# A change to a kernel

A Trainium2 kernel in raw Bass. Each change is traced through the code before it is run; then its result is given, and at the end why.

## The inputs

From the reference program:

~~~python
kernel_name = 'mk_gnn_resnorm_d1_gnn_r8_9e3543'
~~~

The reference program's inputs, by name, type and shape:

~~~text
x: float32 [384, 1024]
src: int32 [6144]
dst: int32 [6144]
edge_type_5: int32 [6144]
L0_gnn_edge_type_weights: float32 [4]
L0_gnn_wq: float32 [1024, 1024]
L0_gnn_bq: float32 [1024]
L0_gnn_wk: float32 [1024, 1024]
L0_gnn_bk: float32 [1024]
L0_gnn_wv: float32 [1024, 1024]
L0_gnn_bv: float32 [1024]
L0_gnn_wiq: float32 [1024, 1024]
L0_gnn_biq: float32 [1024]
L0_gnn_wik: float32 [1024, 1024]
L0_gnn_bik: float32 [1024]
L0_gnn_wiv: float32 [1024, 1024]
L0_gnn_biv: float32 [1024]
L0_gnn_wo: float32 [1024, 1024]
L0_gnn_bo: float32 [1024]
~~~

## The kernel

This version passes the check below. Parts that the changes do not touch are left out, as marked.

~~~python
from contextlib import ExitStack
import concourse.bass as bass
import numpy as np
from concourse import mybir
F32 = mybir.dt.float32
F32R = mybir.dt.float32r
BF16 = mybir.dt.bfloat16
FP16 = mybir.dt.float16
I32 = mybir.dt.int32
ACT = mybir.ActivationFunctionType
ALU = mybir.AluOpType
AX_X = mybir.AxisListType.X
ds = bass.ds
P = 128
N = 384
NT = N // P
F = 1024
KT = F // P
HEADS = 16
D = F // HEADS
PAIRS = HEADS // 2
HALF = 512
ETYPES = 4
LN_EPS = 1e-5
E = 6144
CHUNKS = E // P
GC = 8
GROUPS = CHUNKS // GC
GE = GC * P
PACK = 8
DH = N // PACK
RING = 4
L1_TILES = 3 * KT
IV_TILE = L1_TILES
PAIR_TILE = IV_TILE + KT
WO_TILE = PAIR_TILE + 2 * PAIRS
TILES = WO_TILE + KT
LAST_TILES = TILES - RING
SCORE_PLACES = (3, 4, 5)
TRANSPOSES_FROM, VALUES_FROM = 2, 5
LEAD = 2
POOL_COLS = 832
FIRST_TILES, FIRST_COLS = LEAD + RING, 448
WARM_UP = 16
HALVES = (slice(0, HALF), slice(HALF, F))
V2_PIECES = [[(2 * n + h, HALVES[h]) for h in range(2)] for n in range(NT)]
OUT_PIECES = [[(6, HALVES[0]), (7, HALVES[1])], [(0, HALVES[0]), (1, HALVES[1])],
              [(2, HALVES[0]), (3, slice(HALF, F - HALF // 2)), (4, slice(F - HALF // 2, F))]]
NEG = -3.0e38
SCALE = 1.0 / 8.0
BITS = slice(0, DH)
CODES = slice(DH, 2 * DH)
def pool_cols(t):
    if isinstance(t, int) and t == 1:
        return slice(HALF, HALF + HALF // 2)
    return slice(0, FIRST_COLS if isinstance(t, int) and t < FIRST_TILES else POOL_COLS)
def gnn_layer(nc, x_t, x_rows, weights, bias_cols, bias_rows, edge_weights, edge_cols, edge_rows,
              key_rows, src_rows, out):
    with ExitStack() as ctx:
        def sb(name, shape, dt):
            return ctx.enter_context(nc.sbuf_tensor(name, shape, dt))
        def sem(name):
            return ctx.enter_context(nc.semaphore(name))
        x_hi, x_lo = sb("x_hi", [P, KT, N], F32R), sb("x_lo", [P, KT, N], F32R)
        att_hi, att_lo = x_hi, x_lo
        h_hi, h_lo = sb("h_hi", [P, L1_TILES, N], F32R), sb("h_lo", [P, L1_TILES, N], F32R)
        V0 = 2 * KT
        q_high, k_parts = h_hi[:, V0:V0 + 4, :], h_lo[:, V0:V0 + 4, :]
        q_low = h_hi[:, V0 + 7, :], h_lo[:, V0 + 7, :]
        pt_hi, pt_lo = h_hi[:, V0 + 4:V0 + 7, :], h_lo[:, V0 + 4:V0 + 7, :]
        w_raw = sb("w_raw", [P, RING, F], F32)
# ... lines 72 to 74 left out
        EVEN_HIGH, EVEN_LOW, ODD_LOW, ODD_HIGH, ZERO, ODD_AGAIN = range(6)
# ... lines 76 to 88 left out
        def w_part(t, s, cols):
            if isinstance(t, int) and t >= LAST_TILES:
                place = slice((t - LAST_TILES) * F + cols.start, (t - LAST_TILES) * F + cols.stop)
                return h_hi_flat[:, place], h_lo_flat[:, place]
            return w_hi[:, s, cols], w_lo[:, s, cols]
        def x_raw(k):
            return v2_flat[:, N * k:N * (k + 1)]
        v2_16 = v2_flat.bitcast(BF16)
        node_hot = v2_16[:, 0:NT * GE].rearrange("p (t e) -> p t e", t=NT)
# ... lines 98 to 135 left out
        bank = [ctx.enter_context(nc.psum_tensor(f"bank{i}", [P, HALF], F32)) for i in range(8)]
        acc = bank[6:8]
        score_bank = [bank[i] for i in (0, 1, 2, 3, 0, 1)]
        def pt_bank(a, g):
            if isinstance(a, int) and a == PAIRS - 1:
                return bank[(2, 3)[g % 2]]
            return bank[(0, 2, 3)[g % 3]]
        out_bank = [bank[i] for i in (4, 5)]
        gather_ps = bank[5][:, 0:GC * DH].rearrange("p (c d) -> p c d", c=GC)
        scatter_ps, last_scatter_ps = (b[:, 0:NT * 2 * DH].rearrange("p (t d) -> p t d", t=NT)
                                       for b in (bank[4], acc[1]))
        def v_pair(a):
            return v2[:, :, ds(a * P, P)].rearrange("p n (h d) -> p n h d", h=2)
        def v_slots(par, first, last):
            step = last - first
            return vp[:, par, :, :].rearrange("p n (z d) -> p n z d", z=6)[:, :, first:last + 1:step, :]
        raw_loaded = [sem(f"raw_loaded{s}") for s in range(RING)]
        x_loaded = [sem(f"x_loaded{s}") for s in range(KT)]
# ... lines 154 to 159 left out
        x_hi_done, x_lo_done = sem("x_hi_done"), sem("x_lo_done")
        w_hi_done, w_lo_dve, w_lo_pool = sem("w_hi_done"), sem("w_lo_dve"), sem("w_lo_pool")
        q_doubled = sem("q_doubled")
        first_half_hi, first_half_lo = sem("first_half_hi"), sem("first_half_lo")
# ... lines 164 to 184 left out
            sem(n) for n in ("y_ready", "var_ready", "std_ready", "rstd_ready", "out_act", "out_dve"))
        stored = sem("stored")
        dve_step = sem("dve_step")
        act_step = sem("act_step")
        pool_step = sem("pool_step")
        block = ctx.enter_context(nc.Block())
        @block.sync
        def _(sp):
            def first_tile(s):
                sp.dma_start(w_raw[:, s, :], weights[s, :, :]).then_inc(raw_loaded[s], 16)
            def load_tile(t, s):
                sp.wait_ge(w_hi_done, t - RING + 1)
                sp.wait_ge(w_lo_dve, t - RING + 1)
                sp.wait_ge(w_lo_pool, t - RING + 1)
                sp.dma_start(w_raw[:, s, :], weights[ds(t, 1), :, :].rearrange("a p n -> (a p) n"))\
                  .then_inc(raw_loaded[s], 16)
            def load_rows(g, slot):
                sp.dma_start(keyb[:, slot, :], key_rows[ds(g, 1), :].to_broadcast([P, GE]))\
                  .then_inc(rows_loaded, 16)
                sp.dma_start(srcb[:, slot, :], src_rows[ds(g, 1), :].to_broadcast([P, GE]))\
                  .then_inc(rows_loaded, 16)
            first_tile(0)
            for k in range(KT):
                sp.dma_start(x_raw(k), x_t[:, k, :]).then_inc(x_loaded[k], 16)
            first_tile(1)
            sp.dma_start(bcol[:, :], bias_cols).then_inc(small_loaded, 16)
            sp.dma_start(ew[:, :], edge_weights.to_broadcast([P, ETYPES])).then_inc(small_loaded, 16)
            sp.wait_ge(edge_prep, 1)
            sp.dma_start(key_rows.rearrange("g (c e) -> (g c) e", e=P), er_key[:, :]).then_inc(scratch_stored, 16)
            sp.dma_start(src_rows.rearrange("g (c e) -> (g c) e", e=P), er_src[:, :]).then_inc(scratch_stored, 16)
            first_tile(2)
            sp.wait_ge(scratch_stored, 32)
            load_rows(0, 0)
            first_tile(3)
            with sp.Fori(1, GROUPS) as g:
                for s in range(RING):
                    load_tile(RING * g + s, s)
                    if s == 1:
                        sp.wait_ge(rows_loaded, 32 * g)
                        sp.wait_ge(mov_ready, g)
                        load_rows(g, ds(g % 2, 1))
            sp.dma_start(row[:, :], bias_rows[0:1, :].to_broadcast([P, F])).then_inc(biv_loaded, 16)
            with sp.Fori(GROUPS, TILES // RING) as g:
                for s in range(RING):
                    load_tile(RING * g + s, s)
            for n in range(NT):
                for h, half in enumerate(HALVES):
                    if n < NT - 1:
                        sp.wait_ge(out_act, 2 * n + h + 1)
                    else:
                        sp.wait_ge((out_dve, out_act)[h], (1, 2 * n + 1)[h])
                    sp.dma_start(out[n * P:(n + 1) * P, half], res[:, n, half]).then_inc(stored, 16)
            sp.wait_ge(stored, 16 * 2 * NT)
        @block.gpsimd
        def _(pool):
# ... lines 240 to 246 left out
            nc.gpsimd.affine_select(out=ident[:, :], in_=ident[:, :], compare_op=ALU.not_equal, fill=1.0, base=0,
                                    pattern=[[1, P]], channel_multiplier=-1).then_inc(consts, 1)
            def low_part(t, s):
                pool.wait_ge(w_hi_done, t + 1)
                cols = pool_cols(t)
                hi, lo = w_part(t, s, cols)
                nc.gpsimd.tensor_tensor(lo, w_raw[:, s, cols], hi.bitcast(F32), ALU.subtract)\
                    .then_inc(w_lo_pool, 1)
            def v_low(a, par):
                pool.wait_ge(vp_hi_done, a + 1)
                highs, lows = v_slots(par, EVEN_HIGH, ODD_HIGH), v_slots(par, EVEN_LOW, ODD_LOW)
                for n in range(NT):
                    nc.gpsimd.tensor_tensor(lows[:, n, :, :], v_pair(a)[:, n, :, :],
                                            highs[:, n, :, :].bitcast(F32), ALU.subtract)
                nc.gpsimd.tensor_copy(v_slots(par, ODD_AGAIN - 1, ODD_AGAIN)[:, :, 1, :],
                                      highs[:, :, 1, :].bitcast(F32)).then_inc(vp_done, 1)
            def att_low(a):
                pool.wait_ge(att_hi_done, a + 1)
                nc.gpsimd.tensor_tensor(att_lo[:, ds(a, 1), :].rearrange("p a n -> p (a n)"), att_sum,
                                        att_hi[:, ds(a, 1), :].rearrange("p a n -> p (a n)").bitcast(F32),
                                        ALU.subtract).then_inc(att_lo_done, 1)
            for t in range(FIRST_TILES):
                low_part(t, t % RING)
            with pool.Fori(1, PAIR_TILE // RING) as g:
                for s in range(RING):
                    low_part(RING * g + (s + LEAD), (s + LEAD) % RING)
            def step(j, par):
                t = PAIR_TILE + 2 * j
                s0 = (2 * par + LEAD) % RING
                if not (isinstance(j, int) and j == 0):
                    v_low(j - 1, 1 - par)
                low_part(t + LEAD, s0)
                if not (isinstance(j, int) and j < 2):
                    att_low(j - 2)
                low_part(t + LEAD + 1, s0 + 1)
            step(0, 0)
            step(1, 1)
            pool.wait_ge(res_loaded, 16)
            pool.wait_ge(bo_loaded, 16)
            with pool.Fori(1, PAIRS // 2) as jj:
# ... lines 287 to 289 left out
                step(2 * jj + 1, 1)
            assert PAIRS // 2 - 1 == NT
            low_part(WO_TILE + 2, 2)
            v_low(PAIRS - 1, 1)
            low_part(WO_TILE + 3, 3)
            for i in range(RING):
                if i == 1:
                    att_low(PAIRS - 2)
                if i == RING - 1:
                    att_low(PAIRS - 1)
                low_part(LAST_TILES + i, i)
        @block.scalar
        def _(act):
# ... lines 303 to 306 left out
            def high_part(t, s, raws):
                act.wait_ge(raw_loaded[s], 16 * raws)
                nc.scalar.activation(w_part(t, s, slice(0, F))[0], w_raw[:, s, :], ACT.Copy).then_inc(w_hi_done, 1)
            def split(t, s, raws):
                act.wait_ge(tile_done, t - RING + 1)
                high_part(t, s, raws)
# ... lines 313 to 320 left out
            def group(g, first=False):
                for s in range(RING):
                    t = RING * g + s
                    late = first and s < LEAD
                    if not late:
                        high_part(t + LEAD, (s + LEAD) % RING, g + 1 + (s + LEAD) // RING)
                    act.wait_ge(tile_done, t + 1)
                    nc.scalar.activation(h_hi[:, ds(t, 1), :].rearrange("p a n -> p (a n)"), acc[s % 2][:, 0:N],
                                         ACT.Identity, bias=bcol[:, ds(t, 1)]).then_inc(acc_hi, 1)
                    if late:
                        high_part(t + LEAD, s + LEAD, 1)
                    if s == 1:
                        if first:
                            act.wait_ge(x_lo_done, KT)
                            act.wait_ge(consts_dve, 2)
                        else:
                            act.wait_ge(scattered, g)
                    if s in (1, 2):
                        for c in range(GC // 2 * (s - 1), GC // 2 * s):
                            ins = nc.scalar.activation(edge_hot[:, c, :], iota_h[:, :], ACT.Square,
                                                       bias=src_neg[:, ds(GC * g + c, 1)])
                        ins.then_inc(act_step, 1)
                    if s == 3:
                        for c in range(2):
                            act.wait_ge(act_step, 2 * g + 2)
                            part = edge_hot[:, GC // 2 * c:GC // 2 * (c + 1), :]
                            ins = nc.scalar.activation(part, part, ACT.Relu, bias=1.0, scale=-1.0)
                        ins.then_inc(edge_hot_ready, 1)
# ... lines 349 to 355 left out
            nc.scalar.activation(ew_ln[:, :], ew_exp[:, :], ACT.Ln, bias=1.0).then_inc(softplus_ln, 1)
            for t in range(IV_TILE, PAIR_TILE):
                split(t + LEAD, (t + LEAD) % RING, (t + LEAD) // RING + 1)
            def evacuate(t, u, slot, which):
                act.wait_ge(tile_done, t + 1)
                for h in range(2):
                    here = slice(h * D, (h + 1) * D)
                    ins = nc.scalar.activation((q_high, k_parts)[which][here, 2 * slot + h, :],
                                               acc[which][here, 0:N], ACT.Identity, bias=bcol[here, ds(u, 1)])
                ins.then_inc(acc_hi, 1)
            def double(par, h):
                here, there = slice(h * D, (h + 1) * D), slice((1 - h) * D, (2 - h) * D)
                nc.scalar.activation(q_high[there, 2 * par + h, :], q_high[here, 2 * par + h, :].bitcast(F32),
                                     ACT.Copy).then_inc(q_doubled, 1)
            def att_half_out(a, h):
                pe_groups = 2 * NT * a + (NT + NT * h)
                act.wait_ge(pv_done, pe_groups)
                here, there = slice(h * D, (h + 1) * D), slice((1 - h) * D, (2 - h) * D)
                nc.scalar.activation(att_half[here, :], out_bank[h][there, 0:N], ACT.Copy).then_inc(half_done, 1)
            def att_high(a):
                act.wait_ge(sum_done, 2 * a + 2)
                nc.scalar.activation(att_hi[:, ds(a, 1), :].rearrange("p a n -> p (a n)"), att_sum,
                                     ACT.Copy).then_inc(att_hi_done, 1)
            def v_high(a, par):
                nc.scalar.activation(v_slots(par, EVEN_HIGH, ODD_HIGH), v_pair(a), ACT.Copy).then_inc(vp_hi_done, 1)
            def exps(a, tiles=range(2 * NT)):
                for i in tiles:
                    act.wait_ge(masked, 2 * NT * a + (i + 1))
                    nc.scalar.activation(probs[:, i, :], probs[:, i, :], ACT.Exp, bias=neg_max[:, i:i + 1],
                                         scale=-1.0, accum_out=row_sum[:, i:i + 1]).then_inc(exp_done, 1)
            def pt_high(a, groups):
                for g in groups:
                    act.wait_ge(pt_ready, 2 * NT * a + (g + 1))
                    if g >= NT:
                        act.wait_ge(pv_done, 2 * NT * a + (g - NT + 1))
                    nc.scalar.activation(pt_hi[:, g % 3, :], pt_bank(a, g)[:, 0:N], ACT.Copy)\
                        .then_inc(pt_hi_done, 1)
            def step(j, par, first=0):
                t = PAIR_TILE + 2 * j
                a = j - 1
                s0 = (2 * par + LEAD) % RING
                raws = (t + LEAD) // RING + 1 if isinstance(j, int) else first
                attend = not (isinstance(j, int) and j < 1)
                split(t + LEAD, s0, raws)
                if attend:
                    if isinstance(j, int) and a == 0:
                        act.wait_ge(v2_ready, 2 * NT)
                        act.dma_start(res[:, :, :], x_rows).then_inc(res_loaded, 16)
                        act.dma_start(row[:, :], bias_rows[1:2, :].to_broadcast([P, F])).then_inc(bo_loaded, 16)
                    v_high(a, 1 - par)
                    if isinstance(j, int) and j < 2:
                        exps(a)
                    else:
                        att_half_out(a - 1, 1)
                        exps(a)
                if attend:
                    pt_high(a, (0, 1))
                evacuate(t, L1_TILES + 2 * j, par, 0)
                act.wait_ge(acc_hi, L1_TILES + 1 + 2 * j)
                for h in range(2):
                    if attend:
                        pt_high(a, (2 + h,))
                    double(par, h)
                if not (isinstance(j, int) and j < 2):
                    att_high(a - 1)
                if attend:
                    pt_high(a, (4, 5))
                evacuate(t + 1, L1_TILES + 1 + 2 * j, par, 1)
                if attend:
                    att_half_out(a, 0)
                split(t + LEAD + 1, s0 + 1, raws)
            step(0, 0)
            step(1, 1)
            with act.Fori(1, PAIRS // 2) as jj:
                step(2 * jj, 0, first=jj + (PAIR_TILE + LEAD) // RING + 1)
                step(2 * jj + 1, 1, first=jj + (PAIR_TILE + 2 + LEAD) // RING + 1)
            a = PAIRS - 1
            split(WO_TILE + 2, 2, (WO_TILE + 2) // RING + 1)
            v_high(a, 1)
            att_half_out(a - 1, 1)
            exps(a, range(0, 3))
            split(WO_TILE + 3, 3, (WO_TILE + 3) // RING + 1)
            exps(a, range(3, 6))
            act.wait_ge(tile_done, WO_TILE)
            for i in range(RING):
                if i == 1:
# ... lines 442 to 446 left out
                if i == 3:
                    att_half_out(a, 1)
                    att_high(a)
                high_part(LAST_TILES + i, i, LAST_TILES // RING + 1)
                if i == 1:
                    pt_high(a, (2, 3))
            for n in range(NT):
# ... lines 454 to 456 left out
                act.wait_ge(rstd_ready, n + 1)
                for half in HALVES if n < NT - 1 else HALVES[1:]:
                    nc.scalar.activation(res[:, n, half], res[:, n, half], ACT.Identity, bias=shift[:, n:n + 1],
                                         scale=rstd[:, n:n + 1]).then_inc(out_act, 1)
        @block.vector
        def _(dve):
            steps = [0, 0]
            def then_settle(ins):
                steps[1] += 1
                ins.then_inc(dve_step, 1)
                dve.wait_ge(dve_step, steps[0] + steps[1])
            def new_part(before):
                steps[0], steps[1] = before, 0
# ... lines 470 to 475 left out
            nc.vector.scalar_tensor_tensor(out=er_key[:, :], in0=er[:, 0, :], scalar=float(N), in1=er[:, 1, :],
                                           op0=ALU.mult, op1=ALU.add).then_inc(edge_prep, 1)
            def low_part(t, s):
                dve.wait_ge(w_hi_done, t + 1)
                cols = slice(pool_cols(t).stop, F)
                hi, lo = w_part(t, s, cols)
                nc.vector.tensor_tensor(lo, w_raw[:, s, cols], hi.bitcast(F32), ALU.subtract)\
                    .then_inc(w_lo_dve, 1)
            low_part(0, 0)
            for k in range(KT):
                dve.wait_ge(x_hi_done, k + 1)
                nc.vector.tensor_tensor(x_lo[:, k, :], x_raw(k), x_hi[:, k, :].bitcast(F32),
                                        ALU.subtract).then_inc(x_lo_done, 1)
            half = HALVES[0]
            dve.wait_ge(first_half_hi, 1)
            nc.vector.tensor_tensor(w_lo[:, 1, half], w_raw[:, 1, half], w_hi[:, 1, half].bitcast(F32),
                                    ALU.subtract).then_inc(first_half_lo, 1)
            low_part(1, 1)
            src_i, dst_i, typ_i = ec[:, 0, :], ec[:, 1, :], ec[:, 2, :]
            nc.vector.tensor_scalar(src_neg[:, :], src_i, -1.0, None, ALU.mult)
            nc.vector.scalar_tensor_tensor(out=key[:, :], in0=src_i, scalar=float(N), in1=dst_i,
                                           op0=ALU.mult, op1=ALU.add)
            nc.vector.tensor_scalar(dhi[:, :], dst_i, 3, None, ALU.logical_shift_right)
            nc.vector.tensor_scalar(four[:, :], typ_i, 0.0, float(ETYPES), ALU.is_equal, ALU.mult)
            then_settle(nc.vector.tensor_scalar(dlo[:, :], dst_i, PACK - 1, None, ALU.bitwise_and))
            nc.vector.tensor_tensor(bit[:, :], one_i[:, :], dlo[:, :], ALU.logical_shift_left)
            nc.vector.tensor_tensor(code_i[:, :], four[:, :], typ_i, ALU.add)
            then_settle(nc.vector.tensor_scalar(dlo3[:, :], dlo[:, :], 3.0, None, ALU.mult))
            then_settle(nc.vector.tensor_tensor(packed_i[:, :], code_i[:, :], dlo3[:, :], ALU.logical_shift_left))
            nc.vector.tensor_copy(bitf[:, :], bit[:, :])
            nc.vector.tensor_copy(codef[:, :], packed_i[:, :])
# ... lines 507 to 509 left out
            def one_hots_by_node(g, slot, first=False):
                dve.wait_ge(rows_loaded, 32 * g + 32)
                if not first:
                    dve.wait_ge(gathered, g)
                    for t in range(NT):
                        ins = nc.vector.tensor_scalar(node_hot[:, t, :],
                                                      srcb[:, slot, :].rearrange("p a e -> p (a e)"),
                                                      node_f[:, t:t + 1], None, ALU.is_equal)
                    ins.then_inc(node_hot_ready, 1)
                    dve.wait_ge(mov_ready, g + 1)
                nc.vector.tensor_tensor(sel[:, :, :], iota_i[:, None, 0:DH].to_broadcast([P, GC, DH]),
                                        dhi[:, ds(GC * g, GC)].unsqueeze(2).to_broadcast([P, GC, DH]),
                                        ALU.is_equal)
            def count_later(g, slot, chunks):
                for c in chunks:
                    n = GE - P * c
                    dve.wait_ge(dve_step, steps[0] + steps[1] - 2)
                    steps[1] += 1
                    nc.vector.scalar_tensor_tensor(
                        out=unread[:, c % 3, 0:n], in0=keyb[:, slot, P * c:GE].rearrange("p a e -> p (a e)"),
                        scalar=key[:, ds(GC * g + c, 1)], in1=later[:, 0:n],
                        op0=ALU.is_equal, op1=ALU.mult, accum_out=n_later[:, c:c + 1]).then_inc(dve_step, 1)
            def choose(g, first=False):
                mine = ds(GC * g, GC)
                lost = n_later
                if first:
                    dve.wait_ge(dve_step, steps[0] + steps[1])
                else:
                    dve.wait_ge(gathered, g + 1)
                    then_settle(nc.vector.tensor_tensor(picked[:, :, :], gather_ps, sel[:, :, :], ALU.mult))
                    with nc.allow_low_precision(reason="one term of each sum counts, an integer below 256"):
                        then_settle(nc.vector.reduce_sum(occ_i[:, :], picked[:, :, :], axis=AX_X))
                    then_settle(nc.vector.tensor_tensor(hit[:, :], occ_i[:, :], bit[:, mine], ALU.bitwise_and))
                    lost = lose
                    then_settle(nc.vector.tensor_tensor(lost[:, :], hit[:, :], n_later[:, :], ALU.add))
                nc.vector.scalar_tensor_tensor(out=win_bit[:, :], in0=lost[:, :], scalar=0.0, in1=bitf[:, mine],
                                               op0=ALU.is_equal, op1=ALU.mult)
                then_settle(nc.vector.scalar_tensor_tensor(out=win_code[:, :], in0=lost[:, :], scalar=0.0,
                                                           in1=codef[:, mine], op0=ALU.is_equal, op1=ALU.mult))
                nc.vector.tensor_tensor(mov[:, :, BITS], sel[:, :, :],
                                        win_bit[:, :].unsqueeze(2).to_broadcast([P, GC, DH]), ALU.mult)
                nc.vector.tensor_tensor(mov[:, :, CODES], sel[:, :, :],
                                        win_code[:, :].unsqueeze(2).to_broadcast([P, GC, DH]), ALU.mult)\
                    .then_inc(mov_ready, 1)
            def add_to_table(g, sums, cols=slice(0, 2 * DH)):
                dve.wait_ge(scattered, g)
                then_settle(nc.vector.tensor_tensor(table[:, :, cols], sums[:, :, cols], table[:, :, cols],
                                                    ALU.add))
                nc.vector.tensor_copy(table_bits[:, :, :], table[:, :, BITS]).then_inc(table_ready, 1)
            def evacuate(t, s):
                dve.wait_ge(acc_hi, t + 1)
                nc.vector.scalar_tensor_tensor(
                    out=h_lo[:, ds(t, 1), :].rearrange("p a n -> p (a n)"), in0=acc[s % 2][:, 0:N],
                    scalar=bcol[:, ds(t, 1)],
                    in1=h_hi[:, ds(t, 1), :].rearrange("p a n -> p (a n)").bitcast(F32),
                    op0=ALU.add, op1=ALU.subtract).then_inc(acc_free, 1)
            dve.wait_ge(small_loaded, 32)
            def group(g, slot, first=False):
                t = RING * g
                if first:
                    evacuate(t, 0)
                    low_part(t + LEAD, 2)
                    one_hots_by_node(g, slot, first)
                    count_later(g, slot, range(0, 1))
                else:
                    one_hots_by_node(g, slot)
                    low_part(t + LEAD, 2)
                    count_later(g, slot, range(0, 1))
                    evacuate(t, 0)
                    add_to_table(g, scatter_ps)
                if first:
                    evacuate(t + 1, 1)
                low_part(t + LEAD + 1, 3)
                count_later(g, slot, range(1, 3))
                if not first:
                    evacuate(t + 1, 1)
                count_later(g, slot, range(3, 5))
                low_part(t + LEAD + 2, 0)
                if first:
                    evacuate(t + 2, 2)
                count_later(g, slot, range(5, GC))
                if not first:
                    evacuate(t + 2, 2)
                choose(g, first)
                low_part(t + LEAD + 3, 1)
                evacuate(t + 3, 3)
            group(0, ds(0, 1), first=True)
            before = steps[1]
            STEPS_PER_GROUP = 6 + GC
            with dve.Fori(1, GROUPS) as g:
                new_part(STEPS_PER_GROUP * g + (before - STEPS_PER_GROUP))
                group(g, ds(g % 2, 1))
                assert steps[1] == STEPS_PER_GROUP
            new_part(STEPS_PER_GROUP * (GROUPS - 1) + before)
            def lows(t):
                low_part(t + LEAD, (t + LEAD) % RING)
            lows(IV_TILE)
            lows(IV_TILE + 1)
            add_to_table(GROUPS, last_scatter_ps, CODES)
            then_settle(nc.vector.tensor_copy(tab_i[:, :, :], table[:, :, CODES]))
            for r in range(PACK):
                ins = nc.vector.tensor_scalar(field[:, :, :, r], tab_i[:, :, :], 3 * r, PACK - 1,
                                              ALU.logical_shift_right, ALU.bitwise_and)
            then_settle(ins)
            then_settle(nc.vector.tensor_copy(codes, field[:, :, :, :].rearrange("p t d r -> p t (d r)")))
            then_settle(nc.vector.tensor_scalar(ident4[:, :], ident[:, :], float(ETYPES), None, ALU.mult))
            for t in range(NT):
                ins = nc.vector.scalar_tensor_tensor(out=diag[:, t, :], in0=codes[:, t, t * P:(t + 1) * P],
                                                     scalar=0.0, in1=ident4[:, :], op0=ALU.is_equal,
                                                     op1=ALU.mult)
            then_settle(ins)
            for t in range(NT):
                block_t = codes[:, t, t * P:(t + 1) * P]
                ins = nc.vector.tensor_tensor(block_t, block_t, diag[:, t, :], ALU.add)
            then_settle(ins)
            lows(IV_TILE + 2)
            then_settle(nc.vector.tensor_scalar(ew_pos[:, :], ew[:, :], 0.0, None, ALU.max))
            dve.wait_ge(softplus_ln, 1)
            then_settle(nc.vector.tensor_tensor(soft[:, :], ew_ln[:, :], ew_pos[:, :], ALU.add))
            then_settle(nc.vector.tensor_scalar(soft[:, :], soft[:, :], 1.0 / SCALE, None, ALU.mult))
            then_settle(nc.vector.tensor_scalar(mask[:, :, :], codes, 0.0, NEG, ALU.is_equal, ALU.mult))
            for c in range(ETYPES):
                then_settle(nc.vector.tensor_scalar(pick1, codes, float(c + 1), soft[:, c:c + 1],
                                                    ALU.is_equal, ALU.mult))
                then_settle(nc.vector.tensor_tensor(mask[:, :, :], mask[:, :, :], pick1, ALU.add))
                lows(IV_TILE + 3 + c)
            lows(IV_TILE + 7)
            dve.wait_ge(biv_loaded, 16)
            for n in range(NT):
                for h in range(2):
                    if 2 * n + h < 5:
                        dve.wait_ge(v2_acc, 2 * n + h + 1)
                    else:
                        dve.wait_ge(tile_done, PAIR_TILE)
                    nc.vector.tensor_tensor(v2[:, n, h * HALF:(h + 1) * HALF], bank[2 * n + h][:, :],
                                            row[:, h * HALF:(h + 1) * HALF], ALU.add).then_inc(v2_ready, 1)
            def evacuate_pair(u, slot, which):
                dve.wait_ge(acc_hi, u + 1)
                for h in range(2):
                    here, there = slice(h * D, (h + 1) * D), slice((1 - h) * D, (2 - h) * D)
                    low = k_parts[there, 2 * slot + h, :] if which else q_low[slot][here, :]
                    ins = nc.vector.scalar_tensor_tensor(
                        out=low, in0=acc[which][here, 0:N], scalar=bcol[here, ds(u, 1)],
                        in1=(q_high, k_parts)[which][here, 2 * slot + h, :].bitcast(F32),
                        op0=ALU.add, op1=ALU.subtract)
                ins.then_inc(acc_free, 1)
            def add_halves(a, h):
                dve.wait_ge(half_done, 2 * a + (h + 1))
                if h == 0 and not (isinstance(a, int) and a == 0):
                    dve.wait_ge(att_lo_done, a)
                here = slice(h * D, (h + 1) * D)
                nc.vector.tensor_tensor(att_sum[here, :], out_bank[h][here, 0:N], att_half[here, :], ALU.add)\
                    .then_inc(sum_done, 1)
            def mask_scores(a, i):
                dve.wait_ge(scores_ready, 2 * NT * a + (i + 1))
                dve.sem_inc(scores_seen, 1)
                nc.vector.tensor_tensor_reduce(out=probs[:, i, :], in0=score_bank[i][:, 0:N], in1=mask[:, i // 2, :],
                                               scale=-SCALE, scalar=3.0e38, op0=ALU.add, op1=ALU.min,
                                               accum_out=neg_max[:, i:i + 1]).then_inc(masked, 1)
            def normalise(a, tiles):
                dve.wait_ge(exp_done, 2 * NT * a + (tiles[-1] + 1))
                cols = slice(tiles[0], tiles[-1] + 1, 2)
                then_settle(nc.vector.reciprocal(row_inv[:, cols], row_sum[:, cols]))
                for i in tiles:
                    nc.vector.tensor_scalar(probs[:, i, :], probs[:, i, :], row_inv[:, i:i + 1], None,
                                            ALU.mult).then_inc(probs_ready, 1)
            def pt_low(a, groups):
                for g in groups:
                    dve.wait_ge(pt_hi_done, 2 * NT * a + (g + 1))
                    nc.vector.tensor_tensor(pt_lo[:, g % 3, :], pt_bank(a, g)[:, 0:N],
                                            pt_hi[:, g % 3, :].bitcast(F32), ALU.subtract)\
                        .then_inc(pt_lo_done, 1)
            def attention(a, u=None, par=None):
                if not (isinstance(a, int) and a == 0):
                    dve.wait_ge(pt_ready, 2 * NT * a)
                for i in range(5):
                    mask_scores(a, i)
                normalise(a, (0, 2))
                normalise(a, (4,))
                mask_scores(a, 5)
                if u is None:
                    low_part(WO_TILE + 3, 3)
                normalise(a, (1, 3))
                pt_low(a, (0,))
                normalise(a, (5,))
                pt_low(a, (1,))
                if not (isinstance(a, int) and a == 0):
                    add_halves(a - 1, 1)
                if u is None:
                    low_part(LAST_TILES, 0)
                pt_low(a, (2,))
                if u is not None:
                    evacuate_pair(u, par, 0)
                pt_low(a, (3,))
            def step(j, par):
                t = PAIR_TILE + 2 * j
                a = j - 1
                s0 = (2 * par + LEAD) % RING
                attend = not (isinstance(j, int) and j < 1)
                low_part(t + LEAD, s0)
                if attend:
                    attention(a, L1_TILES + 2 * j, par)
                    pt_low(a, (4, 5))
                else:
                    evacuate_pair(L1_TILES + 2 * j, par, 0)
                evacuate_pair(L1_TILES + 1 + 2 * j, par, 1)
                if attend:
                    add_halves(a, 0)
                low_part(t + LEAD + 1, s0 + 1)
            SOFTMAX_STEPS = 4
            step(0, 0)
            step(1, 1)
            before = steps[0] + steps[1]
            with dve.Fori(1, PAIRS // 2) as jj:
                new_part(2 * SOFTMAX_STEPS * jj + (before - 2 * SOFTMAX_STEPS))
                step(2 * jj, 0)
                step(2 * jj + 1, 1)
                assert steps[1] == 2 * SOFTMAX_STEPS
            new_part(before + 2 * SOFTMAX_STEPS * (PAIRS // 2 - 1))
            a = PAIRS - 1
            low_part(WO_TILE + 2, 2)
            attention(a)
            for i in range(1, RING):
                if i == 2:
                    pt_low(a, (4,))
                    add_halves(a, 0)
                    pt_low(a, (5,))
                if i == 3:
                    add_halves(a, 1)
                low_part(LAST_TILES + i, i)
            dve.wait_ge(res_ready, NT)
            for n in range(NT):
                for i, (b, cols) in enumerate(OUT_PIECES[n]):
                    part = res[:, n, cols]
                    dve.wait_ge(y_ready, 2 * n + i + 1)
                    then_settle(nc.vector.tensor_tensor(part, bank[b][:, 0:cols.stop - cols.start], part, ALU.add))
                    ins = nc.vector.bn_stats(stats[:, n, 6 * i:6 * i + 6], part)
                then_settle(ins)
                nc.vector.bn_aggr(mean_var[:, n, :], stats[:, n, 0:6 * i + 6]).then_inc(var_ready, 1)
                dve.wait_ge(std_ready, n + 1)
                then_settle(nc.vector.reciprocal(rstd[:, n:n + 1], std[:, n:n + 1]))
                nc.vector.scalar_tensor_tensor(out=shift[:, n:n + 1], in0=mean_var[:, n, 0:1], scalar=-1.0,
                                               in1=rstd[:, n:n + 1], op0=ALU.mult, op1=ALU.mult)\
                    .then_inc(rstd_ready, 1)
            left = res[:, n, HALVES[0]]
            nc.vector.tensor_scalar(left, left, mean_var[:, n, 0:1], rstd[:, n:n + 1],
                                    ALU.subtract, ALU.mult).then_inc(out_dve, 1)
        @block.tensor
        def _(pe):
            def tile_ready(t):
                pe.wait_ge(w_lo_dve, t + 1)
                pe.wait_ge(w_lo_pool, t + 1)
            def by_outputs(out_ps, s, k, moving_hi, moving_lo):
                cols = slice(k * P, (k + 1) * P)
                pe.matmul(out_ps, w_hi[:, s, cols], moving_hi, start=(k == 0), stop=False)
                pe.matmul(out_ps, w_hi[:, s, cols], moving_lo, start=False, stop=False)
                return pe.matmul(out_ps, w_lo[:, s, cols], moving_hi, start=False, stop=(k == KT - 1))
            def by_nodes(pieces, t, left_hi, left_lo, start, stop):
                last = []
                for i, (left, which) in enumerate(((left_hi, 0), (left_hi, 1), (left_lo, 0))):
                    for b, cols in pieces:
                        ins = pe.matmul(bank[b][:, 0:cols.stop - cols.start], left,
                                        w_part(t, t % RING, cols)[which],
                                        start=(start and i == 0), stop=(stop and i == 2))
                        if i == 2:
                            last.append(ins)
                return last
            def gather(g):
                pe.wait_ge(table_ready, g)
                pe.wait_ge(node_hot_ready, g)
                for c in range(GC):
                    for t in range(NT):
                        ins = pe.matmul(gather_ps[:, c, :], node_hot[:, t, c * P:(c + 1) * P], table_bits[:, t, :],
                                        start=(t == 0), stop=(t == NT - 1))
                ins.then_inc(gathered, 1)
            def scatter(g, sums, cols=slice(0, 2 * DH)):
                pe.wait_ge(edge_hot_ready, g)
                pe.wait_ge(mov_ready, g + 1)
                for t in range(NT):
                    for c in range(GC):
                        ins = pe.matmul(sums[:, t, cols], edge_hot[:, c, t * P:(t + 1) * P], mov[:, c, cols],
                                        start=(c == 0), stop=(c == GC - 1))
                ins.then_inc(scattered, 1)
# ... lines 793 to 795 left out
            def group(g, first=False):
                for s in range(RING):
                    t = RING * g + s
                    by_halves = first and s == 1
                    if by_halves:
                        pe.wait_ge(first_half_lo, 1)
                    else:
                        tile_ready(t)
                    pe.wait_ge(acc_free, t + 1)
                    for k in range(KT):
                        if first and s == 0:
                            pe.wait_ge(x_lo_done, k + 1)
                        if by_halves and k == KT // 2:
                            tile_ready(t)
                        ins = by_outputs(acc[s % 2][:, 0:N], s, k, x_hi[:, k, :], x_lo[:, k, :])
                    ins.then_inc(tile_done, 1)
                    if s == 0 and not first:
                        scatter(g, scatter_ps)
                    if s == 1 and not first:
                        gather(g)
            group(0, first=True)
            with pe.Fori(1, GROUPS) as g:
                group(g)
            for k in range(KT):
                t = IV_TILE + k
                tile_ready(t)
                if k == 0:
# ... lines 823 to 825 left out
                for n in range(NT):
                    if k == 0 and n == 2:
                        pe.wait_ge(mov_ready, GROUPS + 1)
                    cols = slice(n * P, (n + 1) * P)
                    last = by_nodes(V2_PIECES[n], t, h_hi[:, V0 + k, cols], h_lo[:, V0 + k, cols],
                                    k == 0, k == KT - 1)
# ... lines 832 to 840 left out
            def scores(a, par, b):
                q = slice(b * P, (b + 1) * P)
                if b == 0:
                    pe.wait_ge(q_doubled, 2 * a + 2)
# ... lines 845 to 849 left out
                for h in range(2):
                    here = slice(h * D, (h + 1) * D)
                    pe.matmul(score_bank[2 * b + h][:, 0:N], q_low[par][here, q], k_parts[here, 2 * par + h, :],
                              start=False, stop=True).then_inc(scores_ready, 1)
            def transposes(a, g):
                h, m = divmod(g, NT)
                pe.wait_ge(probs_ready, 2 * NT * a + NT * (h + 1))
                for b in range(NT):
                    ins = pe.transpose(pt_bank(a, g)[:, b * P:(b + 1) * P],
                                       probs[:, 2 * b + h, m * P:(m + 1) * P], ident[:, :])
                ins.then_inc(pt_ready, 1)
            def values(a, par, g):
                h, m = divmod(g, NT)
                if g == 0:
                    pe.wait_ge(vp_done, a + 1)
                if m == 0 and not (isinstance(a, int) and a == 0):
                    pe.wait_ge(sum_done, 2 * a + (h - 1))
                pe.wait_ge(pt_lo_done, 2 * NT * a + (g + 1))
                def product(slots, pt, start=False, stop=False):
                    rows = D * len(slots)
                    return pe.matmul(out_bank[h][0:rows, 0:N], vp[:, par, m, slots.start * D:slots.stop * D],
                                     pt[:, g % 3, :], start=start, stop=stop)
                both = range(ODD_LOW, ODD_HIGH + 1) if h else range(EVEN_HIGH, EVEN_LOW + 1)
# ... lines 873 to 880 left out
            def step(j, par):
                start = isinstance(j, int) and j < 1
                more = not (isinstance(j, int) and j < 2)
                a = j - 1
                t = PAIR_TILE + 2 * j
                for which in range(2):
                    tile_ready(t + which)
                    pe.wait_ge(acc_free, L1_TILES + 2 * j + (which + 1))
                    for k in range(KT):
                        ins = by_outputs(acc[which][:, 0:N], 2 * par + which, k, h_hi[:, which * KT + k, :],
                                         h_lo[:, which * KT + k, :])
                        if k == KT - 1:
                            ins.then_inc(tile_done, 1)
                        if start:
                            continue
                        if which == 0:
                            if more and KT - VALUES_FROM + k < 2 * NT:
                                values(a - 1, par, KT - VALUES_FROM + k)
                            if k == SCORE_PLACES[0]:
                                pe.wait_ge(acc_free, L1_TILES + 2 + 2 * j)
                                if isinstance(a, int) and a == 0:
                                    pe.wait_ge(v2_ready, 2 * NT)
                            if k in SCORE_PLACES:
                                scores(a, 1 - par, SCORE_PLACES.index(k))
                        else:
                            if k >= VALUES_FROM:
                                values(a, 1 - par, k - VALUES_FROM)
                            if 0 <= k - TRANSPOSES_FROM < 2 * NT:
                                transposes(a, k - TRANSPOSES_FROM)
            step(0, 0)
            step(1, 1)
            with pe.Fori(1, PAIRS // 2) as jj:
                step(2 * jj, 0)
                step(2 * jj + 1, 1)
            def project(n, k, pieces=slice(None)):
                if n == 0:
                    tile_ready(WO_TILE + k)
                    pe.wait_ge(att_lo_done, k + 1)
                cols = slice(n * P, (n + 1) * P)
                return by_nodes(OUT_PIECES[n][pieces], WO_TILE + k, att_hi[:, k, cols], att_lo[:, k, cols],
                                k == 0, k == KT - 1)
# ... lines 922 to 968 left out
_OUT = (N, F)
def kernel(x, src, dst, edge_type_5, L0_gnn_edge_type_weights, L0_gnn_wq, L0_gnn_bq, L0_gnn_wk, L0_gnn_bk,
# ... lines 971 to 974 left out
    def by_out(w):
        return np.asarray(w).reshape(KT, P, KT, P).transpose(0, 3, 2, 1).reshape(KT, P, F)
    def by_in(w):
        return np.asarray(w).T.reshape(KT, P, F)
# ... lines 979 to 998 left out
    args = [nc.dram_tensor(n, v.shape, mybir.dt.from_np(v.dtype), kind="ExternalInput").ap()
            for n, v in arrays.items()]
    key_rows = nc.dram_tensor("key_rows", (GROUPS, GE), F32, kind="Internal").ap()
    src_rows = nc.dram_tensor("src_rows", (GROUPS, GE), FP16, kind="Internal").ap()
    out = nc.dram_tensor("out", _OUT, F32, kind="ExternalOutput").ap()
# ... lines 1004 to 1007 left out
~~~

## The check

Each version is built for the chip and then run in the instruction-level simulator with its race detector on. The run must end, and the outputs must be finite and agree with the reference within bounds. A version can fail by a data race, a semaphore race, a deadlock, NaN or inf, wrong values, a read of memory that it has not written, or a refusal by the build. The simulator fills memory that was never written with NaN and refuses most reads of bytes that still belong to an earlier tile.

## Change 1, to the kernel above

~~~diff
--- before.py
+++ after.py
@@ -39,8 +39,7 @@
 SCORE_PLACES = (3, 4, 5)
 TRANSPOSES_FROM, VALUES_FROM = 2, 5
 LEAD = 2
-POOL_COLS = 832
-FIRST_TILES, FIRST_COLS = LEAD + RING, 448
+SHARED_TILES, FIRST_COLS = 2, 448
 WARM_UP = 16
 HALVES = (slice(0, HALF), slice(HALF, F))
 V2_PIECES = [[(2 * n + h, HALVES[h]) for h in range(2)] for n in range(NT)]
@@ -53,7 +52,7 @@
 def pool_cols(t):
     if isinstance(t, int) and t == 1:
         return slice(HALF, HALF + HALF // 2)
-    return slice(0, FIRST_COLS if isinstance(t, int) and t < FIRST_TILES else POOL_COLS)
+    return slice(0, FIRST_COLS if isinstance(t, int) and t < SHARED_TILES else F)
 def gnn_layer(nc, x_t, x_rows, weights, bias_cols, bias_rows, edge_weights, edge_cols, edge_rows,
               key_rows, src_rows, out):
     with ExitStack() as ctx:
@@ -194,7 +193,6 @@
                 sp.dma_start(w_raw[:, s, :], weights[s, :, :]).then_inc(raw_loaded[s], 16)
             def load_tile(t, s):
                 sp.wait_ge(w_hi_done, t - RING + 1)
-                sp.wait_ge(w_lo_dve, t - RING + 1)
                 sp.wait_ge(w_lo_pool, t - RING + 1)
                 sp.dma_start(w_raw[:, s, :], weights[ds(t, 1), :, :].rearrange("a p n -> (a p) n"))\
                   .then_inc(raw_loaded[s], 16)
@@ -216,6 +214,7 @@
             sp.wait_ge(scratch_stored, 32)
             load_rows(0, 0)
             first_tile(3)
+            sp.wait_ge(w_lo_dve, SHARED_TILES)
             with sp.Fori(1, GROUPS) as g:
                 for s in range(RING):
                     load_tile(RING * g + s, s)
@@ -265,7 +264,7 @@
                 nc.gpsimd.tensor_tensor(att_lo[:, ds(a, 1), :].rearrange("p a n -> p (a n)"), att_sum,
                                         att_hi[:, ds(a, 1), :].rearrange("p a n -> p (a n)").bitcast(F32),
                                         ALU.subtract).then_inc(att_lo_done, 1)
-            for t in range(FIRST_TILES):
+            for t in range(LEAD + RING):
                 low_part(t, t % RING)
             with pool.Fori(1, PAIR_TILE // RING) as g:
                 for s in range(RING):
@@ -491,6 +490,7 @@
             nc.vector.tensor_tensor(w_lo[:, 1, half], w_raw[:, 1, half], w_hi[:, 1, half].bitcast(F32),
                                     ALU.subtract).then_inc(first_half_lo, 1)
             low_part(1, 1)
+            assert SHARED_TILES == 2
             src_i, dst_i, typ_i = ec[:, 0, :], ec[:, 1, :], ec[:, 2, :]
             nc.vector.tensor_scalar(src_neg[:, :], src_i, -1.0, None, ALU.mult)
             nc.vector.scalar_tensor_tensor(out=key[:, :], in0=src_i, scalar=float(N), in1=dst_i,
@@ -568,30 +568,25 @@
                 t = RING * g
                 if first:
                     evacuate(t, 0)
-                    low_part(t + LEAD, 2)
                     one_hots_by_node(g, slot, first)
                     count_later(g, slot, range(0, 1))
                 else:
                     one_hots_by_node(g, slot)
-                    low_part(t + LEAD, 2)
                     count_later(g, slot, range(0, 1))
                     evacuate(t, 0)
                     add_to_table(g, scatter_ps)
                 if first:
                     evacuate(t + 1, 1)
-                low_part(t + LEAD + 1, 3)
                 count_later(g, slot, range(1, 3))
                 if not first:
                     evacuate(t + 1, 1)
                 count_later(g, slot, range(3, 5))
-                low_part(t + LEAD + 2, 0)
                 if first:
                     evacuate(t + 2, 2)
                 count_later(g, slot, range(5, GC))
                 if not first:
                     evacuate(t + 2, 2)
                 choose(g, first)
-                low_part(t + LEAD + 3, 1)
                 evacuate(t + 3, 3)
             group(0, ds(0, 1), first=True)
             before = steps[1]
@@ -601,10 +596,6 @@
                 group(g, ds(g % 2, 1))
                 assert steps[1] == STEPS_PER_GROUP
             new_part(STEPS_PER_GROUP * (GROUPS - 1) + before)
-            def lows(t):
-                low_part(t + LEAD, (t + LEAD) % RING)
-            lows(IV_TILE)
-            lows(IV_TILE + 1)
             add_to_table(GROUPS, last_scatter_ps, CODES)
             then_settle(nc.vector.tensor_copy(tab_i[:, :, :], table[:, :, CODES]))
             for r in range(PACK):
@@ -622,7 +613,6 @@
                 block_t = codes[:, t, t * P:(t + 1) * P]
                 ins = nc.vector.tensor_tensor(block_t, block_t, diag[:, t, :], ALU.add)
             then_settle(ins)
-            lows(IV_TILE + 2)
             then_settle(nc.vector.tensor_scalar(ew_pos[:, :], ew[:, :], 0.0, None, ALU.max))
             dve.wait_ge(softplus_ln, 1)
             then_settle(nc.vector.tensor_tensor(soft[:, :], ew_ln[:, :], ew_pos[:, :], ALU.add))
@@ -632,8 +622,6 @@
                 then_settle(nc.vector.tensor_scalar(pick1, codes, float(c + 1), soft[:, c:c + 1],
                                                     ALU.is_equal, ALU.mult))
                 then_settle(nc.vector.tensor_tensor(mask[:, :, :], mask[:, :, :], pick1, ALU.add))
-                lows(IV_TILE + 3 + c)
-            lows(IV_TILE + 7)
             dve.wait_ge(biv_loaded, 16)
             for n in range(NT):
                 for h in range(2):
@@ -687,26 +675,19 @@
                 normalise(a, (0, 2))
                 normalise(a, (4,))
                 mask_scores(a, 5)
-                if u is None:
-                    low_part(WO_TILE + 3, 3)
                 normalise(a, (1, 3))
                 pt_low(a, (0,))
                 normalise(a, (5,))
                 pt_low(a, (1,))
                 if not (isinstance(a, int) and a == 0):
                     add_halves(a - 1, 1)
-                if u is None:
-                    low_part(LAST_TILES, 0)
                 pt_low(a, (2,))
                 if u is not None:
                     evacuate_pair(u, par, 0)
                 pt_low(a, (3,))
             def step(j, par):
-                t = PAIR_TILE + 2 * j
                 a = j - 1
-                s0 = (2 * par + LEAD) % RING
                 attend = not (isinstance(j, int) and j < 1)
-                low_part(t + LEAD, s0)
                 if attend:
                     attention(a, L1_TILES + 2 * j, par)
                     pt_low(a, (4, 5))
@@ -715,7 +696,6 @@
                 evacuate_pair(L1_TILES + 1 + 2 * j, par, 1)
                 if attend:
                     add_halves(a, 0)
-                low_part(t + LEAD + 1, s0 + 1)
             SOFTMAX_STEPS = 4
             step(0, 0)
             step(1, 1)
@@ -727,16 +707,11 @@
                 assert steps[1] == 2 * SOFTMAX_STEPS
             new_part(before + 2 * SOFTMAX_STEPS * (PAIRS // 2 - 1))
             a = PAIRS - 1
-            low_part(WO_TILE + 2, 2)
             attention(a)
-            for i in range(1, RING):
-                if i == 2:
-                    pt_low(a, (4,))
-                    add_halves(a, 0)
-                    pt_low(a, (5,))
-                if i == 3:
-                    add_halves(a, 1)
-                low_part(LAST_TILES + i, i)
+            pt_low(a, (4,))
+            add_halves(a, 0)
+            pt_low(a, (5,))
+            add_halves(a, 1)
             dve.wait_ge(res_ready, NT)
             for n in range(NT):
                 for i, (b, cols) in enumerate(OUT_PIECES[n]):
@@ -757,8 +732,9 @@
         @block.tensor
         def _(pe):
             def tile_ready(t):
-                pe.wait_ge(w_lo_dve, t + 1)
                 pe.wait_ge(w_lo_pool, t + 1)
+                if isinstance(t, int) and t < SHARED_TILES:
+                    pe.wait_ge(w_lo_dve, t + 1)
             def by_outputs(out_ps, s, k, moving_hi, moving_lo):
                 cols = slice(k * P, (k + 1) * P)
                 pe.matmul(out_ps, w_hi[:, s, cols], moving_hi, start=(k == 0), stop=False)
~~~

### Trace

1. The diff, in order.
   - Constants: `POOL_COLS` and `FIRST_TILES` go, `SHARED_TILES = 2` comes.
   - `pool_cols(t)`: from tile 2 on, Pool takes all 1024 columns.
   - `load_tile` (SP): loses `wait_ge(w_lo_dve, t - RING + 1)`. One `wait_ge(w_lo_dve, SHARED_TILES)` stands before the loop.
   - Pool: the loop bound is spelled `LEAD + RING`, still 6.
   - DVE: an assert is added. Every `low_part` after tile 1 is removed from `group`, the mask section, `attention`, `step` and the tail; `lows` goes, and unused `t` and `s0` go.
   - PE `tile_ready`: waits on `w_lo_pool`, and on `w_lo_dve` only for a Python int below 2.

2. Are all w_lo columns written? Tile 0: Pool 0:448, DVE 448:1024. Tile 1: Pool 512:768, DVE 0:512 through `first_half_lo`, DVE 768:1024 through `low_part(1, 1)`. Tile 2 and later, register-valued `t` included: Pool 0:1024. The tiles from `LAST_TILES` go through `w_part` into `h_hi_flat`/`h_lo_flat` with `slice(0, F)`, offsets 0 to 4095, inside 24*384 = 9216. There is no hole. The Pool operands are all in SBUF and the instruction form is unchanged, so it stays legal for GpSimd.

3. Counts. `w_lo_dve` now ends at 2: `low_part(0, 0)` and `low_part(1, 1)`. The remaining waits on it ask for 1 (tile 0), 2 (tile 1) and 2 (SP), so none asks for more than arrives. Can the SP wait block itself? DVE tile 1 needs `w_hi_done` 2, which needs `raw_loaded[1]`; `first_tile(1)` is issued before the wait. `w_lo_pool` still rises once per tile. No cycle appears.

4. Reloading w_raw. Tile 4, slot 0: SP needs `w_hi_done` 1, `w_lo_pool` 1 and `w_lo_dve` 2. Tile 5, slot 1: `w_lo_pool` 2, with DVE's two tile-1 pieces before `w_lo_dve` 2 on the strict-FIFO queue. A middle tile, 20: `w_lo_pool` 17 covers tile 16, whose only low-part writer is Pool. These reloads are covered.

5. Overwriting w_lo. Pool's tile t waits `w_hi_done` t+1. In `group`, ACT issues `high_part(t + LEAD)` after waiting `tile_done` t; tile 6 replaces tile 2 in slot 2 after `tile_done` 4. In `split` it is `tile_done` t-3. PE is finished with the old part, and the ACT wait carries to Pool. For `LAST_TILES`, ACT first waits `tile_done` `WO_TILE`, so the old h tiles 0 to 10 have been consumed. That closes the buffer side.

6. DVE neighbours. Does any same-engine read lose a separating instruction? `sel` is written in `one_hots_by_node`; `count_later` follows, and `choose` reads it after a full wait on `dve_step` when first, or after waiting `gathered` and settling otherwise. Table, codes, mask and softmax steps use `then_settle`. `att_sum` is read by other engines through `sum_done`. `steps[1]` still gains 14 per group and 8 per pair of steps, since `low_part` never counted. Dependencies within DVE do not rest on the removed instructions.

7. The dropped wait in `tile_ready` also told PE how far DVE had progressed. Which PSUM reads by DVE leaned on that?
   - `scatter_ps`, bank 4: `add_to_table(5, scatter_ps)` precedes `choose(5)`. PE waits `mov_ready` `GROUPS + 1` = 7 before the V2 pieces in banks 4 and 5; with one prior increment, implied by `scatter(g)` waiting g+1, this is choose(5). Closed, and `gather_ps` in bank 5 is read inside choose(5) too.
   - v2 banks 0 to 5: scores at a = 0 wait `v2_ready` 6. Closed.
   - pt banks: `values` waits `pt_lo_done`; score banks also have the `probs_ready` chain, besides partly unseen `scores` lines.

8. That leaves `last_scatter_ps`, in `acc[1]` = bank 7. Its reader is DVE: `add_to_table(GROUPS, last_scatter_ps, CODES)`, after `dve.wait_ge(scattered, 6)`, following `evacuate(23, 3)`. The next printed PE write to bank 7 is `step(0, 0)`, which = 1: tile `PAIR_TILE + 1` = 33, `by_outputs(acc[1][:, 0:N], ...)` with start at k = 0. PE's waits there are `tile_ready(33)` and `acc_free` 24 + 0 + 2 = 26.

9. What does `acc_free` 26 cover? The initial count follows from the scores wait: in step j, `acc_free` 26 + 2j must mean both parts of pair j-1 are evacuated, that is 24 + 2j evacuations, so the initial count is 2. Hence 26 at tile 33 means the 24 evacuations of tiles 0 to 23. The last is `evacuate(23, 3)`, which DVE runs before `add_to_table(GROUPS, ...)`. That wait says nothing about the table read.

10. How did the old code order the two? DVE ran `lows(IV_TILE)` and `lows(IV_TILE + 1)`, tiles 26 and 27, then `add_to_table` with its settle, then `lows(IV_TILE + 2)`, tile 28. PE's `tile_ready(28)` waited `w_lo_dve` 29, so from k = 4 of the IV tiles on PE was behind the read of bank 7. The change removes that edge.

11. Is there another chain? `tile_ready(33)` waits `w_lo_pool` 34, from Pool, from `w_hi_done` 34, from ACT `split(33)`, from `raw_loaded` and `tile_done` 30. SP's load of tile 33 waits `w_hi_done` 30 and `w_lo_pool` 30. None passes through DVE after `add_to_table(6)`. The softplus edge runs from ACT to DVE (`softplus_ln`), the wrong way. `table_ready` 6 is incremented after the read, but the printed PE code waits it only in `gather(g)`, up to 5. `v2_ready` is first waited at j = 1, later than tile 33. Lines 823-825, 832-840 and ACT's 349-355 are not shown; a `table_ready` wait there would close it, and is not assumed.

12. Consequence. PE's write to bank 7 and DVE's read of bank 7 columns have no printed ordering. The Trainium skill's PSUM page says engines on one bank and quadrant at once collide, without arbitration, and calls for a semaphore guard by bank. In time the read is probably long finished when tile 33 starts, but elapsed time is no ordering for a race detector.

13. Remaining places. In the tail, banks 6 and 7 are rewritten by the output projection; its waits are partly unseen. Nothing suggests a hang, NaN or build refusal.

14. Forecast: weights, counts and buffers hold. The one fault found is the lost DVE-to-PE edge guarding bank 7 between `add_to_table(GROUPS, last_scatter_ps, CODES)` and tile 33. A data race is the expected first failure, tempered by the unseen PE lines.

Verdict before the run: it fails with a data race (chance of passing: 35 in 100).

### Result

The version passed the check. It also gave the right result on a Trainium2 chip.

## Why change 1 passed

A near version failed with a data race:

~~~text
RaceCondition: Single-core race (core 0)
WRITE(w_raw) without proper synchronization with prior op READ(w_raw) which is DVE instruction #7, but this WRITE is only synchronized with DVE instructions through #6. The current op is SDMA packets on HWDGE queue of SP (qSPDynamicHW) engines 0,1,2,3,4,5,6,7,8,9,10,11,12,13,14,15 (#18 on engine 0).
Prior Instruction I-1029 : DVE TensorTensor wait:S[w_hi_done]>=1 out=[dt.float32r@w_lo_set+448:[[4096, 128], [1, 576]]] in=[dt.float32@w_raw_set+448:[[4096, 128], [1, 576]], dt.float32@w_hi_set+448:[[4096, 128], [1, 576]]] op=AluOpType.subtract  update:S[w_lo_dve]++1
[cut]
~~~

From that version to this one:

~~~diff
--- before.py
+++ after.py
@@ -215,4 +215,5 @@
             load_rows(0, 0)
             first_tile(3)
+            sp.wait_ge(w_lo_dve, SHARED_TILES)
             with sp.Fori(1, GROUPS) as g:
                 for s in range(RING):
~~~

The easiest place to break is the reload of `w_raw` slots 0 and 1. DVE still reads raw columns of tiles 0 and 1 only; `pool_cols` gives Pool all F columns from tile 2 on. `load_tile` now waits for `w_hi_done` and `w_lo_pool`, and neither shows that DVE has finished. The single `sp.wait_ge(w_lo_dve, SHARED_TILES)` before SP's loop covers this: `low_part(0, 0)` and `low_part(1, 1)` each add one, and the earlier half-tile read precedes the second on DVE's FIFO queue.

The near version lacks only that line. Its message names an SP-queue WRITE of `w_raw` against the DVE read at `w_raw_set+448`, 576 columns, which increments `w_lo_dve`. That is 448:1024 of tile 0, so the write is the load of tile 4 into slot 0. Before the change, `sp.wait_ge(w_lo_dve, t - RING + 1)` in `load_tile` protected this read.

The rule comes from the code and the message: a DMA may overwrite a slot only after a wait or an explicit drain covering every compute reader. Later tiles need no DVE wait, because Pool is then the only low-part reader. Likewise `tile_ready` keeps `w_lo_dve` for tiles 0 and 1. The version gave the right result on a chip; the near version on a chip is not run.

The trace in hindsight. Step 14 went wrong in weight; the facts it drew from steps 8 to 12 hold for the printed code. Step 4 had closed the real risk with the right line, and steps 2 and 3 counted its columns and increments correctly. Step 6 is loose on one point: in a later group the first read of `sel`, in the `picked` product, comes before that product's settle. The earlier waits on `dve_step`, in `add_to_table` and `count_later`, cover it. Step 10 rightly saw that the old `tile_ready(28)` put PE behind `add_to_table(GROUPS, last_scatter_ps, CODES)`, and step 9 rightly found that `acc_free` 26 covers only the 24 evacuations, given an initial 2.

Step 14 then turned step 12's "no printed ordering" into the expected failure. It gave too little weight to the chance that the lost incidental edge was not the only one. Step 11 had itself named the unprinted PE lines where a `table_ready` wait could stand. The printed code does increment `table_ready` after that read, but shows no wait for 6 on PE, so it leaves bank 7 open instead of proving a race.

The passing version shows no detected race there. If a line orders that read before tile 33, it is not printed.

To carry over. When one engine hands its share of a buffer to another after the first tiles, check that each reload of a slot the first engine still read waits for that engine; one wait before the loop suffices if it covers the last such read. A lost incidental ordering is a proven race only when no unprinted line can restore it.
